# A change to a kernel

A Trainium2 kernel in raw Bass. Each change is traced through the code before it is run; then its result is given, and at the end why.

## The inputs

From the reference program:

~~~python
kernel_name = 'mk_decoder_postln_d1_seqx_r8_2612d7'
~~~

The reference program's inputs, by name, type and shape:

~~~text
x: float32 [128, 64, 128]
ctx_1024: float32 [128, 64, 128]
mask_BxS2_ik0: int32 [128, 64]
L0_attn_ln1_g: float32 [128]
L0_attn_ln1_b: float32 [128]
L0_attn_wq: float32 [128, 128]
L0_attn_wk: float32 [128, 128]
L0_attn_wv: float32 [128, 128]
L0_attn_wo: float32 [128, 128]
L0_attn_ln2_g: float32 [128]
L0_attn_ln2_b: float32 [128]
L0_attn_w1: float32 [128, 512]
L0_attn_w2: float32 [512, 128]
L0_xattn_WQ: float32 [128, 128]
L0_xattn_WK: float32 [128, 128]
L0_xattn_WV: float32 [128, 128]
L0_xattn_WO: float32 [128, 128]
L0_ffn_cond: float32 [4, 512, 64]
L0_ffn_mask: float32 [4, 512]
L0_ffn_W_shared: float32 [128, 128]
L0_ffn_W_expert: float32 [128, 128]
L0_ffn_W_gate: float32 [128, 7]
L0_ffn_bias: float32 [128]
~~~

## The kernel

This version passes the check below. Parts that the changes do not touch are left out, as marked.

~~~python
from contextlib import ExitStack
import numpy as np
import concourse.bass as bass
from concourse import mybir
F32 = mybir.dt.float32
BF16 = mybir.dt.bfloat16
I32 = mybir.dt.int32
I8 = mybir.dt.int8
ALU = mybir.AluOpType
ACT = mybir.ActivationFunctionType
AX = mybir.AxisListType
P = 128
B, S, D = 128, 64, 128
H = 16
DH = D // H
FF = 512
NF = FF // P
NT = B * S // P
TG = 4
NG = NT // TG
GW = TG * P
HV = DH + 1
HH = H // 2
FH = D // 2
QB = 4
QW = P // QB
HDMA = 5
ARENA = 2 * HH * GW
# ... lines 29 to 31 left out
MOE_BANK = [5, 4, 6, 5]
EPS = 1e-5
DEN_EPS = 1e-6
# ... lines 35 to 41 stand in the diff
        return es.enter_context(nc.sbuf_tensor(name, shape, dt))
    def pb(name, shape, dt=F32):
        return es.enter_context(nc.psum_tensor(name, shape, dt))
    def sem(name):
        return es.enter_context(nc.semaphore(name))
    x_tiles = x.rearrange("(n p) d -> p n d", p=P)
    out_tiles = out.rearrange("(n p) d -> p n d", p=P)
    with es:
        X = sb("X", [P, NT, D])
        X1 = sb("X1", [P, NT, D])
# ... lines 52 to 59 left out
        w_xo = sb("w_xo", [P, D])
        w_moe = sb("w_moe", [P, 2 * D + NE])
        affine = sb("affine", [P, 4])
# ... lines 63 to 74 stand in the diff
        stats = sb("stats", [P, TG, 6])
        mv = [sb(f"mv{i}", [P, TG, 2]) for i in range(2)]
        veps = sb("veps", [P, TG])
# ... lines 78 to 92 left out
        hT = [sb(f"hT{i}", [P, GW]) for i in range(2)]
        att = [sb(f"att{i}", [P, TG, D]) for i in range(2)]
        attT = sb("attT", [P, GW])
        proj_sb = [sb(f"proj_sb{i}", [P, TG, D]) for i in range(2)]
        den = sb("den", [P, 2, TG * HH])
        rec = sb("rec", [P, 2, TG * HH])
        lev = [sb(f"lev{f}", [P, GW], I8) for f in range(NF)]
# ... lines 100 to 115 stand in the diff
        top_e = sb("top_e", [P, TG, TOPW])
        top_z = sb("top_z", [P, TG])
        top_p = sb("top_p", [P, TG, 2])
# ... lines 119 to 121 left out
        with ExitStack() as early_memory:
            arena = early_memory.enter_context(nc.sbuf_tensor("arena", [P, ARENA], F32))
        k_exp = [sb(f"k_exp{i}", [P, HH, GW]) for i in range(2)]
        used = 0
        def part(*shape):
            nonlocal used
            size = int(np.prod(shape))
            used += size
            flat = arena[:, used - size:used]
            names = "abc"[:len(shape)]
            if len(shape) == 1:
                return flat
            return flat.rearrange(f"p ({' '.join(names)}) -> p {' '.join(names)}",
                                  **{n: d for n, d in zip(names, shape)})
        expqk = [part(2, GW) for _ in range(2)]
        phi_q = [part(GW) for _ in range(2)]
        phi_k = [part(TG, D) for _ in range(2)]
        v_ext = [part(TG, H * HV) for _ in range(2)]
        kv_m = [part(2, TG, HH * HV) for _ in range(2)]
        pair = [pb(f"pair{i}", [P, 2, 512]) for i in range(4)]
        def bank(i):
            return pair[i // 2][:, i % 2, :]
        w1_loaded, w_loaded = sem("w1_loaded"), sem("w_loaded")
        x_loaded = [sem(f"x_loaded{i}") for i in range(2)]
        ctx_loaded = [sem(f"ctx_loaded{i}") for i in range(2)]
        out_stored = sem("out_stored")
        const_step, const_ready, const_dve = sem("const_step"), sem("const_ready"), sem("const_dve")
        passed = {e.engine: sem(f"passed_{n}") for n, e in
                  (("act", nc.scalar), ("dve", nc.vector), ("pool", nc.gpsimd), ("sp", nc.sync))}
        class Norm:
            def __init__(self, name):
                self.stats, self.mv, self.eps, self.rstd, self.offs, self.done = (
                    sem(f"{name}_{n}") for n in ("stats", "mv", "eps", "rstd", "offs", "done"))
        ln1, ln2, ln_a, ln_b, ln_c = (Norm(n) for n in ("ln1", "ln2", "ln_a", "ln_b", "ln_c"))
        xn_xposed, hT_ready = sem("xn_xposed"), sem("hT_ready")
        q_done, kv_done = sem("q_done"), sem("kv_done")
        expq_ready, expk_ready, v_ready = sem("expq_ready"), sem("expk_ready"), sem("v_ready")
        negq_ready, mink_ready = sem("negq_ready"), sem("mink_ready")
        phiq_ready, phik_ready = sem("phiq_ready"), sem("phik_ready")
        kvsum_done, kvm_ready, num_done = sem("kvsum_done"), sem("kvm_ready"), sem("num_done")
        den_ready, rec_ready, att_ready = sem("den_ready"), sem("rec_ready"), sem("att_ready")
        att_xposed, attT_ready, proj_done = sem("att_xposed"), sem("attT_ready"), sem("proj_done")
        projsb_ready = sem("projsb_ready")
        x1_ready, xs_ready = sem("x1_ready"), sem("xs_ready")
        h2_xposed, h2T_ready = sem("h2_xposed"), sem("h2T_ready")
        up_done, gel_ready = sem("up_done"), sem("gel_ready")
        lev_even, lev_odd = sem("lev_even"), sem("lev_odd")
        down_done, ysum_ready = sem("down_done"), sem("ysum_ready")
        y_copied, y_xposed, yT_ready = sem("y_copied"), sem("y_xposed"), sem("yT_ready")
        xq_done, xk_done, q_ready, k_ready = (sem(n) for n in
            ("xq_done", "xk_done", "q_ready", "k_ready"))
# ... lines 173 to 179 stand in the diff
        future_ready = sem("future_ready")
        xrec_ready, xatt_ready, xatt_xposed, xattT_ready = (sem(n) for n in
            ("xrec_ready", "xatt_ready", "xatt_xposed", "xattT_ready"))
        xproj_done, y1_ready, y2_xposed, y2T_ready, bias_ready = (sem(n) for n in
            ("xproj_done", "y1_ready", "y2_xposed", "y2T_ready", "bias_ready"))
        moe_done, moe_ready = sem("moe_done"), sem("moe_ready")
        top_ready, topd_ready, tope_ready, gate_step, osum_ready = (sem(n) for n in
            ("top_ready", "topd_ready", "tope_ready", "gate_step", "osum_ready"))
        block = es.enter_context(nc.Block())
        def after(eng, semaphore, count):
            if not isinstance(count, int) or count > 0:
                eng.wait_ge(semaphore, count)
        def apart(eng):
            eng.sem_inc(passed[eng.engine])
        def early(s):
            return isinstance(s, int) and s < 0
# ... lines 196 to 200 left out
        def exists(g):
            return not isinstance(g, int) or 0 <= g < NG
        def up_bank(s, f):
            return (6, 7, 2, 3)[f] if s == 0 else 2 + f
        def shifted(n, half):
            return 3 * (n // 2) + (3 if n % 2 else half + 1)
        def probability_rows(n):
            return s_early[n // 2 % 2] if n % 2 else s_late
# ... lines 209 to 238 left out
        def ln_rows_pool(pool, ln, g, rows, outs, mv, negm, rstd):
# ... lines 240 to 244 left out
            for t in range(TG):
                last = nc.gpsimd.tensor_scalar(outs(t), rows(t), negm[:, t:t + 1], rstd[:, t:t + 1],
                                               ALU.add, ALU.mult)
            last.then_inc(ln.done, 1)
        def ln_rows_act(act, ln, g, rows, outs, rstd, offs):
            act.wait_ge(ln.offs, g * 2 + 2)
            apart(act)
            for t in range(TG):
                last = nc.scalar.activation(outs(t), rows(t), ACT.Identity, bias=offs[:, t:t + 1],
                                            scale=rstd[:, t:t + 1])
            last.then_inc(ln.done, 1)
        def ln_rows(dve, ln, g, rows, outs, mv, rstd):
            dve.wait_ge(ln.rstd, g + 1)
            for t in range(TG):
                last = nc.vector.tensor_scalar(outs(t), rows(t), mv[:, t, 0:1], rstd[:, t:t + 1],
                                               ALU.subtract, ALU.mult)
            last.then_inc(ln.done, 1)
        weights1_sp = [(w_kv[:, 0:D], wk), (w_kv[:, D:2 * D], wv), (w_o[:, :], wo)]
        weights1_act = [(affine[:, 0:1], ln1_g), (affine[:, 1:2], ln1_b), (w_q[:, :], wq)]
        weights = [(affine[:, 2:3], ln2_g), (affine[:, 3:4], ln2_b), (w_1[:, :], w1),
                   (w_2[:, :, :], w2.rearrange("(f p) d -> p f d", p=P)),
                   (w_xq[:, :], xq), (w_xk[:, :], xk), (w_xv[:, :], xv), (w_xo[:, :], xo),
                   (w_moe[:, 0:D], w_shared_t), (w_moe[:, D:2 * D], w_expert_t),
                   (w_moe[:, 2 * D:], w_gate), (bias_bc[:, :], bias.partition_broadcast(P)),
                   (mask_i[:, :], mask)]
# ... lines 270 to 272 left out
        def _(sp):
            def load_x(g, p):
                sp.dma_start(X[:, tiles(g), :], x_tiles[:, tiles(g), :]).then_inc(x_loaded[p], 16)
# ... lines 276 to 281 stand in the diff
            load_x(0, 0)
            for dst, src in weights1_sp:
                sp.dma_start(dst, src).then_inc(w1_loaded, 16)
            load_x(1, 1)
            for dst, src in weights:
                sp.dma_start(dst, src).then_inc(w_loaded, 16)
            for g in range(2, NG):
# ... lines 289 to 294 stand in the diff
                after(sp, s_done, g * TG - TG)
                if isinstance(g, int) and g < 2:
                    sp.wait_ge(zeroed, g + 1)
                for b in range(2):
                    for h in range(HDMA):
                        rows = slice(b * S + h * DH, b * S + (h + 1) * DH)
                        sp.dma_start(k_exp[q][rows, h, :], k_sb[rows, :])\
                            .then_inc(kexp_loaded[q], 16)
            def phase3(s, p):
                if exists(s + 1):
                    spread_k(s + 1, 1 - p)
# ... lines 306 to 311 stand in the diff
            sp.wait_ge(out_stored, 16 * NG)
        @block.gpsimd
        def _(pool):
            count = 0
            def const(op):
                nonlocal count
                count += 1
                op.then_inc(const_step, 1)
                pool.wait_ge(const_step, count)
# ... lines 321 to 335 left out
            const(nc.gpsimd.memset(ident[:, :], 0.0))
            const(select(out=ident[:, :], in_=ident[:, :], compare_op=ALU.not_equal, fill=1.0,
                         base=0, pattern=[[-1, P]], channel_multiplier=1))
            const(nc.gpsimd.memset(head_mask[:, :, :], 1.0))
            for b in range(2):
                m = head_mask[b * FH:(b + 1) * FH, :, :]
                const(select(out=m, in_=m, compare_op=ALU.is_ge, fill=0.0, base=0,
                             pattern=[[-DH, HH], [0, HV]], channel_multiplier=1))
                const(select(out=m, in_=m, compare_op=ALU.is_ge, fill=0.0, base=DH - 1,
                             pattern=[[DH, HH], [0, HV]], channel_multiplier=-1))
            for i in range(2):
                heads = v_ext[i].rearrange("p t (h e) -> p t h e", e=HV)
# ... lines 348 to 354 stand in the diff
                const(select(out=m, in_=m, compare_op=ALU.is_ge, fill=0.0, base=0,
# ... lines 356 to 361 stand in the diff
            for i in range(2):
# ... lines 363 to 368 stand in the diff
                if exists(s - 2):
                    r = s - 2
                    pool.wait_ge(projsb_ready, r + 1)
                    apart(pool)
# ... lines 373 to 388 left out
            def copy_y(g, p):
# ... lines 390 to 392 left out
                apart(pool)
                nc.gpsimd.tensor_copy(y_in[p][:, :, :], X[:, tiles(g), :]).then_inc(y_copied, 1)
            def spread_k(g, q, heads):
                for h in heads:
                    last = nc.gpsimd.tensor_scalar(k_exp[q][:, h, :], k_sb[:, :],
                                                   half_mask[:, h:h + 1], 0.0, ALU.mult, ALU.add)
                return last
# ... lines 400 to 413 stand in the diff
                if exists(s + 2) and not early(s):
                    copy_y(s + 2, p)
                g, q = s + 1, 1 - p
                if exists(g):
                    pool.wait_ge(k_ready, g + 1)
                    after(pool, s_done, g * TG - TG)
                    spread_k(g, q, range(HDMA, HH)).then_inc(kexp_ready, 1)
                if exists(s - 2):
                    pool.wait_ge(moe_ready, (s - 1) * TG)
                    nc.gpsimd.tensor_tensor(moe_out[p][:, :, 0:D], moe_out[p][:, :, 0:D],
                                            bias_bc[:, :].unsqueeze(1).broadcast_to([P, TG, D]),
                                            ALU.add).then_inc(bias_ready, 1)
                if exists(s - 1):
                    r = s - 1
                    ln_deviation(pool, ln_b, r, mv_b, veps_b, rstd_b[0])
# ... lines 429 to 434 stand in the diff
                    ln_rows_pool(pool, ln_c, o, lambda t: moe_out[p][:, t, 0:D],
                                 lambda t: X[:, o * TG + t, :], mv_c, negm_c, rstd_c)
                if exists(s + 1) and not early(s):
                    future_keys(2 * s + 2)
            pipeline(pool, phase1, last=NG)
            phase2(0, 0)
            phase1(NG + 1, 1)
            phase2(1, 1)
            pool.wait_ge(x1_ready, NG)
            for s in range(2):
# ... lines 445 to 447 left out
            copy_y(1, 1)
            phase2(NG - 1, 1)
            pool.wait_ge(w_loaded, ALL_WEIGHTS)
            phase3(-1, 1)
            phase2(NG, 0)
            future_keys(0)
            pool.wait_ge(ln_a.done, NG)
            pipeline(pool, phase3, first=0, last=NG + 1)
        @block.scalar
        def _(act):
            for dst, src in weights1_act:
                act.dma_start(dst, src).then_inc(w1_loaded, 16)
            nc.scalar.preload_act_table(ACT.Exp)
            def rows_h(g, p):
                act.wait_ge(xn_xposed, g + 1)
                after(act, q_done, g - 1)
                nc.scalar.activation(hT[p][:, :], bank(0), ACT.Identity, bias=affine[:, 1:2],
                                     scale=affine[:, 0:1]).then_inc(hT_ready, 1)
            def rows_h2(g, p):
# ... lines 467 to 471 left out
                nc.scalar.activation(hT[p][:, :], bank(0), ACT.Identity, bias=affine[:, 3:4],
# ... lines 473 to 476 left out
            def phase1(s, p):
                g, q, r = s + 1, 1 - p, s - 1
                if exists(s - 2):
                    act.wait_ge(proj_done, s - 1)
                    after(act, x1_ready, s - 3)
                    nc.scalar.activation(proj_sb[p][:, :, :].rearrange("p t d -> p (t d)"), bank(1),
                                         ACT.Copy).then_inc(projsb_ready, 1)
                if exists(r):
                    act.wait_ge(att_xposed, r + 1)
                    after(act, proj_done, r)
                    nc.scalar.activation(attT[:, :], bank(0), ACT.Copy).then_inc(attT_ready, 1)
# ... lines 488 to 511 left out
            def quantise_even(s, f):
                act.wait_ge(up_done, s * NF + f + 1)
                after(act, gel_ready, s * NF - NF + f + 1)
                nc.scalar.activation(lev[f][:, :], bank(up_bank(s, f)), ACT.Copy, scale=1.0 / QSTEP)\
# ... lines 516 to 520 left out
            def phase2(s, p):
                g, q = s + 1, 1 - p
                if exists(s):
# ... lines 524 to 526 left out
                    after(act, down_done, s - 1)
# ... lines 528 to 535 left out
                if exists(s):
                    gelu(s, p, NF - 2)
                    gelu(s, p, NF - 1)
# ... lines 539 to 553 stand in the diff
                nc.scalar.activation(moe_out[p][:, t, 0:2 * D + NE],
                                     bank(MOE_BANK[t])[:, 0:2 * D + NE], ACT.Copy)\
                    .then_inc(moe_ready, 1)
            def phase3(s, p, slots=range(TG)):
                nxt, prev, q = s + 1, s - 1, 1 - p
                for t in slots:
                    if t == 0 and exists(s - 2):
                        collect((s - 2) * TG + TG - 1, TG - 1, p)
                    if t == 0 and exists(nxt):
                        act.wait_ge(y_xposed, nxt + 1)
                        after(act, xq_done, nxt)
                        nc.scalar.activation(yT[:, :], bank(4), ACT.Copy).then_inc(yT_ready, 1)
                    if exists(s):
                        copy_pT(s * TG + t, t % 2)
                    if t == 0 and exists(nxt):
# ... lines 569 to 572 left out
                        nc.scalar.activation(k_sb[:, :], bank(5), ACT.Copy).then_inc(k_ready, 1)
# ... lines 574 to 577 left out
                    if t == 0 and exists(prev):
                        act.wait_ge(xatt_xposed, prev + 1)
                        after(act, xproj_done, prev)
                        nc.scalar.activation(attT[:, :], bank(6), ACT.Copy).then_inc(xattT_ready, 1)
                    if t == TG - 1 and exists(prev):
                        act.wait_ge(y2_xposed, prev + 1)
                        after(act, moe_done, prev * TG)
                        nc.scalar.activation(y2T[:, :], bank(6), ACT.Copy).then_inc(y2T_ready, 1)
# ... lines 586 to 590 left out
                    if t == 1 and exists(nxt):
                        act.wait_ge(xq_done, nxt + 1)
                        after(act, s_done, nxt * TG - TG)
                        nc.scalar.activation(qT[q][:, :], bank(4), ACT.Copy).then_inc(q_ready, 1)
                    if t == 2 and exists(nxt):
                        after(act, pv_done, nxt * TG - TG)
                        act.wait_ge(xv_done, nxt + 1)
                        for h in range(2):
                            rows = slice(h * S, (h + 1) * S)
                            last = nc.scalar.activation(
                                v2[q][rows, :, :, h, 0:DH],
                                bank(4)[rows, :].rearrange("p (b i e) -> p b i e", i=HH, e=DH),
                                ACT.Copy)
                        last.then_inc(v2_ready, 1)
# ... lines 605 to 607 left out
            quantise_even(0, 0)
            phase1(NG, 0)
            quantise_even(0, 2)
# ... lines 611 to 617 stand in the diff
            phase3(-1, 1, slots=range(2, TG))
            phase2(NG + 1, 1)
            act.wait_ge(down_done, NG)
            pipeline(act, phase3, first=0, last=NG + 1)
        @block.vector
        def _(dve):
# ... lines 624 to 628 left out
                statistics1(g, g)
            dve.wait_ge(const_ready, 1)
            def constants():
# ... lines 632 to 644 stand in the diff
                used = (ln1.done, NG - 1 + g) if g < 2 else (ln2.done, g - 1)
                dve.wait_ge(ln1.mv, NG)
                ln_statistics(dve, ln2, g, lambda t: X1[:, g * TG + t, :], stats, mv[p], *used)
# ... lines 648 to 650 left out
            def kv_sum(s, p):
                dve.wait_ge(kvsum_done, s + 1)
                after(dve, num_done, s - 1)
                nc.vector.tensor_tensor(
                    kv_m[p],
                    pair[1][:, :, 0:TG * HH * HV].rearrange("p b (t c) -> p b t c", t=TG),
                    head_mask[:, :, :].rearrange("p h e -> p (h e)").unsqueeze(1).unsqueeze(1)
                    .broadcast_to([P, 2, TG, HH * HV]), ALU.mult).then_inc(kvm_ready, 1)
            def attend(s, p):
                dve.wait_ge(num_done, s + 1)
                after(dve, att_xposed, s - 1)
                src = pair[2][:, :, 0:TG * HH * HV].rearrange("p a (c e) -> p a c e", e=HV)
                nc.vector.tensor_scalar(den[:, :, :], src[:, :, :, DH], DEN_EPS, None, ALU.add)\
# ... lines 664 to 667 left out
                for a in range(2):
                    last = nc.vector.tensor_tensor(
                        att[p][:, :, FH * a:FH * (a + 1)].rearrange("p t (h e) -> p t h e", e=DH),
                        src[:, a, :, 0:DH].rearrange("p (t h) e -> p t h e", t=TG),
                        rec[:, a, :].rearrange("p (t h) -> p t h", t=TG).unsqueeze(3)
# ... lines 673 to 707 left out
            def phase2(s, p):
# ... lines 709 to 719 left out
                if exists(r):
                    dve.wait_ge(down_done, r + 1)
                    dve.wait_ge(xs_ready, r + 1)
                    nc.vector.tensor_tensor(X[:, tiles(r), :], X[:, tiles(r), :],
                                            bank(6 + q).rearrange("p (t d) -> p t d", d=D), ALU.add)\
# ... lines 725 to 728 left out
            def xattend(n, p, t):
                dve.wait_ge(pv_done, n + 1)
                src = bank(7)[:, 0:H * HV].rearrange("p (h e) -> p h e", e=HV)
                nc.vector.reciprocal(rec[:, 0, 0:H], src[:, :, DH]).then_inc(xrec_ready, 1)
                dve.wait_ge(xrec_ready, n + 1)
                nc.vector.tensor_tensor(att[p][:, t, :].rearrange("p (h e) -> p h e", e=DH),
                                        src[:, :, 0:DH],
                                        rec[:, 0, 0:H].unsqueeze(2).broadcast_to([P, H, DH]),
                                        ALU.mult).then_inc(xatt_ready, 1)
            def shift(n, par):
                dve.wait_ge(s_done, n + 1)
                width = QW if n % 2 else S
                scores = pair[par][:, :, 0:HH * width].rearrange("p a (h k) -> p a h k", k=width)
                nc.vector.tensor_reduce(neg_max[par][:, :].rearrange("p (a h) -> p a h", a=2), scores,
# ... lines 743 to 752 stand in the diff
                    for half in range(2):
                        heads = slice(HH * half, HH * (half + 1))
                        nc.vector.tensor_tensor(
                            rows[:, heads, :], scores[:, half, :, :],
                            neg_max[par][:, heads].unsqueeze(2).broadcast_to([P, HH, S]),
                            ALU.add).then_inc(sub_ready, 1)
            def gate_top(g, p):
                apart(dve)
# ... lines 761 to 766 left out
                nc.vector.tensor_tensor(top[:, :, :], top[:, :, :],
                                        top_z[:, :].unsqueeze(2).broadcast_to([P, TG, TOPW]),
                                        ALU.subtract).then_inc(topd_ready, 1)
            def gate_weights(g):
# ... lines 771 to 779 left out
                chain(nc.vector.tensor_tensor(top_p[:, :, :], top_e[:, :, 0:2],
                                              top_s[:, :].unsqueeze(2).broadcast_to([P, TG, 2]),
                                              ALU.mult))
                chain(nc.vector.tensor_reduce(top_z[:, :], top_p[:, :, :], AX.X, ALU.add))
                chain(nc.vector.reciprocal(top_s[:, :], top_z[:, :]))
                chain(nc.vector.tensor_tensor(top_w[:, :, :], top_p[:, :, :],
                                              top_s[:, :].unsqueeze(2).broadcast_to([P, TG, 2]),
                                              ALU.mult))
                chain(nc.vector.tensor_reduce(top_sum[:, :], top_w[:, :, :], AX.X, ALU.add))
            def mixture(g, p):
                dve.wait_ge(bias_ready, g + 1)
                for t in range(TG):
                    last = nc.vector.scalar_tensor_tensor(
                        moe_out[p][:, t, 0:D], moe_out[p][:, t, D:2 * D], top_sum[:, t:t + 1],
                        moe_out[p][:, t, 0:D], ALU.mult, ALU.add)
                last.then_inc(osum_ready, 1)
                dve.wait_ge(osum_ready, g + 1)
                ln_statistics(dve, ln_c, g, lambda t: moe_out[p][:, t, 0:D], stats_c, mv_c,
                              ln_c.offs, g)
            def phase3(s, p, slots=range(TG)):
                prev, old, q = s - 1, s - 2, 1 - p
                for t in slots:
                    if exists(s) if t < TG - 1 else exists(s + 1):
                        shift(s * TG + t + 1, (t + 1) % 2)
                    if t == 1 and exists(prev):
                        dve.wait_ge(xproj_done, prev + 1)
                        nc.vector.tensor_tensor(X[:, tiles(prev), :], X[:, tiles(prev), :],
                                                bank(6).rearrange("p (t d) -> p t d", d=D), ALU.add)\
# ... lines 808 to 832 left out
        def _(pe):
# ... lines 834 to 839 left out
            def kv_products(s, p):
# ... lines 841 to 843 left out
                for t in range(TG):
                    for half in range(2):
                        feats = slice(half * FH, (half + 1) * FH)
                        for b in range(2):
                            rows = slice(b * S, (b + 1) * S)
# ... lines 849 to 938 left out
            def phase2(s, p, blocks=range(NF)):
# ... lines 940 to 943 left out
                for t in range(TG):
                    if t == 2 and exists(g):
                        xpose_rows2(g, q)
                    if exists(r):
# ... lines 948 to 950 left out
                        for f in range(NF):
                            last = nc.tensor.matmul(bank(6 + q)[:, P * t:P * (t + 1)],
                                                    gel[:, q, f, P * t:P * (t + 1)], w_2[:, f, :],
                                                    start=(f == 0), stop=(f == NF - 1))
                if exists(r):
                    last.then_inc(down_done, 1)
            def scores(n, t, p):
                after(pe, pT_ready, n - 1)
                first, width = (0, QW) if n % 2 else (QW, S)
                for half in range(2):
                    rows = slice(half * FH, (half + 1) * FH)
                    for b in range(QB):
                        batch = (t // 2 * QB + b) * S
                        keys = k_exp[p][rows, :, batch:batch + width]
                        nc.tensor.matmul(pair[t % 2][b * QW:(b + 1) * QW, half, 0:HH * width],
                                         qT[p][rows, batch + first:batch + first + QW], keys,
                                         start=True, stop=False)
                for half in range(2):
                    rows = slice(half * FH, half * FH + QW)
                    future = causal_bf[rows, :].rearrange("p (h k) -> p h k", k=S)[:, :, S - width:]
                    for b in range(QB):
                        last = nc.tensor.matmul(pair[t % 2][b * QW:(b + 1) * QW, half, 0:HH * width],
                                                ident_bf[rows, rows], future,
                                                start=False, stop=True)
# ... lines 975 to 991 stand in the diff
                            bank(7)[b * QW:(b + 1) * QW, 2 * HV * i:2 * HV * (i + 1)],
                            pT[t % 2][:, P * i + b * QW:P * i + (b + 1) * QW],
                            v2[p][:, t // 2 * QB + b, i, :, :].rearrange("p h e -> p (h e)"),
                            start=True, stop=True)
                last.then_inc(pv_done, 1)
            def project_qk(src, w, dst, done):
                nc.tensor.matmul(dst, w[:, :], src[:, :], start=True, stop=True).then_inc(done, 1)
            def project_v(q):
                for u in range(2 * TG):
                    for h in range(2):
                        last = nc.tensor.matmul(bank(4)[h * S:(h + 1) * S, FH * u:FH * (u + 1)],
                                                cT[q][:, S * u:S * (u + 1)],
                                                w_xv[:, FH * h:FH * (h + 1)],
                                                start=True, stop=True)
                last.then_inc(xv_done, 1)
            def moe(g, t):
                nc.tensor.matmul(bank(MOE_BANK[t])[:, 0:2 * D + NE], y2T[:, P * t:P * (t + 1)],
                                 w_moe[:, :], start=True, stop=True).then_inc(moe_done, 1)
            def phase3(s, p, slots=range(TG)):
                g, q, r = s + 1, 1 - p, s - 1
                for t in slots:
                    if t < TG - 1 and exists(s):
                        scores(s * TG + t + 1, t + 1, p)
# ... lines 1015 to 1042 left out
                    if t == 0 and exists(g):
# ... lines 1044 to 1046 left out
                        project_qk(cT[q], w_xk, bank(5), xk_done)
                    if t == 0 and exists(r):
                        pe.wait_ge(xatt_ready, r * TG + TG)
                        after(pe, moe_ready, (s - 1) * TG - 1)
                        for u in range(TG):
                            tokens = bank(6).rearrange("p (c b w q) -> p c w b q", b=QB, w=2, q=QW)
                            last = nc.tensor.transpose(tokens[:, u // 2, 1 - u % 2, :, :],
                                                       att[q][:, u, :], ident[:, :])
                        last.then_inc(xatt_xposed, 1)
                    if t == 1 and exists(g):
                        pe.wait_ge(yT_ready, g + 1)
                        project_qk(yT, w_xq, bank(4), xq_done)
                    if exists(s):
                        if t == 0:
                            pe.wait_ge(v2_ready, s + 1)
                        weigh_values(s * TG + t, t, p)
                    if t == 3 and exists(r):
                        pe.wait_ge(y2T_ready, r + 1)
                        if exists(g):
                            pe.wait_ge(v2_ready, g + 1)
# ... lines 1067 to 1071 left out
            pe.wait_ge(attT_ready, NG)
            phase2(1, 1, blocks=(2, 3))
            pipeline(pe, phase2, first=2, last=NG - 1)
# ... lines 1075 to 1099 stand in the diff
        a[n] = a[n].T
    a["L0_xattn_WV"] = a["L0_xattn_WV"].reshape(width, H // 2, 2, DH).transpose(0, 2, 1, 3) \
        .reshape(width, width)
    nc = bacc.Bacc("TRN2", target_bir_lowering=False, num_devices=1)
    arrays, args = {}, []
    for n in _ORDER:
        v = np.ascontiguousarray(a[n])
# ... lines 1107 to 1109 left out
    args.append(nc.dram_tensor("out_rows", (tokens, width), F32, kind="ExternalOutput").ap())
    decoder_layer(nc, *args)
    r = run_bass_kernel_spmd(nc, [arrays], core_ids=[0])
    return r.results[0]["out_rows"].reshape(inputs["x"].shape)
~~~

## The check

Each version is built for the chip and then run in the instruction-level simulator with its race detector on. The run must end, and the outputs must be finite and agree with the reference within bounds. A version can fail by a data race, a semaphore race, a deadlock, NaN or inf, wrong values, a read of memory that it has not written, or a refusal by the build. The simulator fills memory that was never written with NaN and refuses most reads of bytes that still belong to an earlier tile.

## Change 1, to the kernel above

~~~diff
--- before.py
+++ after.py
@@ -35,7 +35,7 @@
 QSTEP = 0.1
 NEG = -2.0 ** 32
 LOWEST = -3.0e38
-def decoder_layer(nc, x, ctx, mask, ln1_g, ln1_b, wq, wk, wv, wo, ln2_g, ln2_b, w1, w2,
+def decoder_layer(nc, x, ctx, mask, mask_early, ln1_g, ln1_b, wq, wk, wv, wo, ln2_g, ln2_b, w1, w2,
                   xq, xk, xv, xo, w_shared_t, w_expert_t, w_gate, bias, out):
     es = ExitStack()
     def sb(name, shape, dt=F32):
@@ -63,12 +63,13 @@
         bias_bc = sb("bias_bc", [P, D])
         mask_i = sb("mask_i", [P, NT], I32)
         row_scale = sb("row_scale", [P, NT])
-        row_masked = sb("row_masked", [P, NT])
+        late_key = sb("late_key", [P, 1])
+        mask_rows = [sb(f"mask_rows{i}", [P, 2, P], I32) for i in range(2)]
+        future = [sb(f"future{i}", [P, P]) for i in range(2)]
         ident = sb("ident", [P, P])
         ident_bf = sb("ident_bf", [P, P], BF16)
         head_mask = sb("head_mask", [P, HH, HV])
         half_mask = sb("half_mask", [P, HH])
-        causal = sb("causal", [P, HH, S])
         causal_bf = sb("causal_bf", [P, HH * S], BF16)
         minus_half = sb("minus_half", [P, TG])
         minus_one = sb("minus_one", [P, TG])
@@ -100,16 +101,18 @@
         gel = sb("gel", [P, 2, NF, GW])
         big = gel[:, :, :, :].rearrange("p q f n -> p (q f n)")
         s_late = big[:, 0:1024]
-        s_early = [big[:, 1024:2048], sb("s_early1", [P, H * S])[:, :]]
-        pT = [big[:, 2048 + 1024 * i:2048 + 1024 * (i + 1)] for i in range(2)]
+        s_early = [big[:, 1024 + 512 * i:1024 + 512 * (i + 1)] for i in range(2)]
+        pT = [big[:, 2048:3072], big[:, 3072:3584]]
         cT = [sb(f"cT{i}", [P, GW]) for i in range(2)]
         y_in = xn
         yT = hT[0]
         qT = [sb(f"qT{i}", [P, GW]) for i in range(2)]
         k_sb = sb("k_sb", [P, GW])
         v2 = [sb(f"v2{i}", [P, 2 * TG, HH, 2, HV]) for i in range(2)]
+        v4 = [sb(f"v4{i}", [P, 2 * TG, QB, QB, HV]) for i in range(2)]
         neg_max = [sb(f"neg_max{i}", [P, H]) for i in range(2)]
         y2 = sb("y2", [P, TG, D])
+        causal = y2[:, :, :].rearrange("p t d -> p (t d)").rearrange("p (h k) -> p h k", k=S)
         y2T = sb("y2T", [P, GW])
         moe_out = [sb(f"moe_out{i}", [P, TG, 2 * D + TOPW]) for i in range(2)]
         top = sb("top", [P, TG, TOPW])
@@ -173,7 +176,8 @@
         zeroed = sem("zeroed")
         kexp_ready = sem("kexp_ready")
         kexp_loaded = [sem(f"kexp_loaded{i}") for i in range(2)]
-        xv_done, v2_ready = sem("xv_done"), sem("v2_ready")
+        xv_done, v2_ready, v4_ready = sem("xv_done"), sem("v2_ready"), sem("v4_ready")
+        mask_loaded = [sem(f"mask_loaded{i}") for i in range(2)]
         s_done, max_ready, sub_ready, exp_ready = (sem(n) for n in
             ("s_done", "max_ready", "sub_ready", "exp_ready"))
         p_xposed, pT_ready, pv_done = sem("p_xposed"), sem("pT_ready"), sem("pv_done")
@@ -276,6 +280,10 @@
             def load_ctx(g, p):
                 sp.dma_start(cT[p][:, :], ctx[:, GW * g:GW * (g + 1)])\
                     .then_inc(ctx_loaded[p], 16)
+            def load_mask(g, p):
+                src = mask_early[2 * g:2 * g + 2, :].rearrange("n p -> (n p)")
+                sp.dma_start(mask_rows[p][:, :, :].rearrange("p n q -> p (n q)"),
+                             src.partition_broadcast(P)).then_inc(mask_loaded[p], 16)
             def store(g):
                 sp.wait_ge(ln_c.done, g + 1)
                 sp.dma_start(out_tiles[:, tiles(g), :], X[:, tiles(g), :]).then_inc(out_stored, 16)
@@ -289,6 +297,7 @@
                 sp.wait_ge(x_loaded[g % 2], g // 2 * 16)
                 load_x(g, g % 2)
             load_ctx(0, 0)
+            load_mask(0, 0)
             def spread_k(g, q):
                 sp.wait_ge(k_ready, g + 1)
                 apart(sp)
@@ -306,6 +315,9 @@
                 if exists(s + 2):
                     after(sp, xv_done, s + 1)
                     load_ctx(s + 2, p)
+                if exists(s + 1) and s >= 0:
+                    after(sp, future_ready, 2 * s)
+                    load_mask(s + 1, 1 - p)
                 if exists(s - 2):
                     store(s - 2)
             pipeline(sp, phase3, last=NG + 1)
@@ -348,7 +360,8 @@
                 const(nc.gpsimd.memset(heads[:, :, :, DH:HV], 1.0))
                 pool.sem_inc(const_ready)
                 rows1(i, i)
-            const(nc.gpsimd.memset(causal[:, :, :], 0.0))
+            const(nc.gpsimd.memset(causal, 0.0))
+            const(nc.gpsimd.memset(late_key[:, :], 0.0))
             const(nc.gpsimd.memset(half_mask[:, :], 1.0))
             for b in range(2):
                 m = half_mask[b * S:(b + 1) * S, :]
@@ -356,6 +369,7 @@
                              pattern=[[-DH, HH]], channel_multiplier=1))
                 const(select(out=m, in_=m, compare_op=ALU.is_ge, fill=0.0, base=DH - 1,
                              pattern=[[DH, HH]], channel_multiplier=-1))
+                nc.gpsimd.memset(late_key[b * S + QW:(b + 1) * S, :], 1.0)
                 c = causal[b * S:(b + 1) * S, :, :]
                 const(select(out=c, in_=c, compare_op=ALU.is_ge, fill=NEG, base=S - QW,
                              pattern=[[0, HH], [-1, S]], channel_multiplier=1))
@@ -363,6 +377,9 @@
                 const(nc.gpsimd.memset(v2[i][:, :, :, :, :], 0.0))
                 for h in range(2):
                     const(nc.gpsimd.memset(v2[i][h * S:(h + 1) * S, :, :, h, DH:HV], 1.0))
+                const(nc.gpsimd.memset(v4[i][:, :, :, :, :], 0.0))
+                for j in range(QB):
+                    const(nc.gpsimd.memset(v4[i][j * QW:(j + 1) * QW, :, :, j, DH:HV], 1.0))
                 const(nc.gpsimd.memset(moe_out[i][:, :, 2 * D + NE:], LOWEST))
             pool.sem_inc(const_ready)
             def phase1(s, p):
@@ -400,14 +417,22 @@
             def zero(buffer):
                 nc.gpsimd.memset(buffer[:, 0:HDMA, :], 0.0).then_inc(zeroed, 1)
             def future_keys(m):
-                if m < 2:
-                    pool.wait_ge(const_dve, 5)
-                    pool.wait_ge(down_done, NG)
-                else:
-                    pool.wait_ge(p_xposed, 2 * m - 2)
-                rows = s_early[m % 2].rearrange("p (h k) -> p h k", k=S)[:, :, QW:]
-                nc.gpsimd.tensor_copy(rows, row_masked[:, 2 * m + 1:2 * m + 2].unsqueeze(2)
-                                      .broadcast_to([P, H, S - QW])).then_inc(future_ready, 1)
+                g = m // 2
+                pool.wait_ge(mask_loaded[g % 2], g // 2 * 16 + 16)
+                after(pool, pv_done, 2 * m - 2)
+                nc.gpsimd.tensor_scalar(future[m % 2][:, :], mask_rows[g % 2][:, m % 2, :], 0.0,
+                                        late_key[:, 0:1], ALU.not_equal, ALU.mult)\
+                    .then_inc(future_ready, 1)
+            def spread_v(g, q):
+                pool.wait_ge(v2_ready, g + 1)
+                heads = v2[q].rearrange("p u (i j) h e -> p u i j h e", j=2)
+                for j in range(2):
+                    for h in range(2):
+                        slot = 2 * j + h
+                        last = nc.gpsimd.tensor_copy(
+                            v4[q][slot * QW:(slot + 1) * QW, :, :, slot, 0:DH],
+                            heads[h * S:h * S + QW, :, :, j, h, 0:DH])
+                last.then_inc(v4_ready, 1)
             def phase3(s, p):
                 if exists(s):
                     future_keys(2 * s + 1)
@@ -429,6 +454,8 @@
                     after(pool, y2_xposed, r)
                     ln_rows_pool(pool, ln_b, r, lambda t: X[:, r * TG + t, :],
                                  lambda t: y2[:, t, :], mv_b, negm_b, rstd_b[0])
+                if exists(g):
+                    spread_v(g, q)
                 if exists(s - 2):
                     o = s - 2
                     ln_deviation(pool, ln_c, o, mv_c, veps_c, rstd_c)
@@ -539,15 +566,16 @@
             def probabilities(n):
                 for half in range(1 if n % 2 else 2):
                     act.wait_ge(sub_ready, shifted(n, half))
-                    rows = probability_rows(n).rearrange("p (h k) -> p h k", k=S)
-                    part = rows[:, :, 0:QW] if n % 2 else rows[:, HH * half:HH * (half + 1), :]
+                    rows = probability_rows(n)
+                    part = rows if n % 2 else rows[:, GW * half:GW * (half + 1)]
                     nc.scalar.activation(part, part, ACT.Exp, scale=row_scale[:, n:n + 1])\
                         .then_inc(exp_ready, 1)
             def copy_pT(n, par):
                 act.wait_ge(p_xposed, n + 1)
                 after(act, pv_done, n - 1)
-                nc.scalar.activation(pT[par], pair[par][:, :, :].rearrange("p a c -> p (a c)"),
-                                     ACT.Copy).then_inc(pT_ready, 1)
+                flat = pair[par][:, :, :].rearrange("p a c -> p (a c)")
+                nc.scalar.activation(pT[par], flat[:, 0:GW] if n % 2 else flat, ACT.Copy)\
+                    .then_inc(pT_ready, 1)
             def collect(n, t, p):
                 act.wait_ge(moe_done, n + 1)
                 after(act, ln_c.done, n // TG - 1)
@@ -611,7 +639,7 @@
             phase1(NG + 1, 1)
             pipeline(act, phase2, first=0, last=NG - 1)
             nc.scalar.preload_act_table(ACT.Exp)
-            act.wait_ge(const_dve, 5)
+            act.wait_ge(const_dve, 4)
             act.wait_ge(const_ready, 3)
             phase3(-1, 1, slots=(0, 1))
             phase2(NG, 0)
@@ -632,13 +660,11 @@
                 dve.wait_ge(w_loaded, ALL_WEIGHTS)
                 nc.vector.tensor_scalar(row_scale[:, :], mask_i[:, :], 0.0, float(DH) ** -0.5,
                                         ALU.is_equal, ALU.mult).then_inc(const_dve, 1)
-                nc.vector.tensor_scalar(row_masked[:, :], mask_i[:, :], 0.0, None,
-                                        ALU.not_equal).then_inc(const_dve, 1)
                 dve.wait_ge(const_ready, 3)
                 nc.vector.tensor_copy(ident_bf[:, :], ident[:, :]).then_inc(const_dve, 1)
                 nc.vector.tensor_tensor(w_moe[:, 0:D], w_moe[:, 0:D], ident[:, :], ALU.add)\
                     .then_inc(const_dve, 1)
-                nc.vector.tensor_copy(causal_bf[:, :], causal[:, :, :].rearrange("p h k -> p (h k)"))\
+                nc.vector.tensor_copy(causal_bf[:, :], causal.rearrange("p h k -> p (h k)"))\
                     .then_inc(const_dve, 1)
             def statistics2(g, p):
                 dve.wait_ge(x1_ready, g + 1)
@@ -743,10 +769,10 @@
                                         AX.X, ALU.max, negate=True).then_inc(max_ready, 1)
                 dve.wait_ge(max_ready, n + 1)
                 after(dve, p_xposed, n - 3 if n % 2 else n - 1)
-                rows = probability_rows(n).rearrange("p (h k) -> p h k", k=S)
+                rows = probability_rows(n).rearrange("p (h k) -> p h k", k=width)
                 if n % 2:
                     nc.vector.tensor_tensor(
-                        rows.rearrange("p (a h) k -> p a h k", a=2)[:, :, :, 0:QW], scores,
+                        rows.rearrange("p (a h) k -> p a h k", a=2), scores,
                         neg_max[par][:, :].rearrange("p (a h) -> p a h", a=2).unsqueeze(3)
                         .broadcast_to([P, 2, HH, QW]), ALU.add).then_inc(sub_ready, 1)
                 else:
@@ -975,17 +1001,33 @@
                 last.then_inc(s_done, 1)
             def turn_probabilities(n, t):
                 flat = pair[t % 2][:, :, :].rearrange("p a c -> p (a c)")
-                for i in range(HH):
+                for i in range(HH // 2 if n % 2 else HH):
                     if i % (HH // 2) == 0:
                         pe.wait_ge(exp_ready, shifted(n, 2 * i // HH))
-                    if i == 0 and n % 2:
-                        pe.wait_ge(future_ready, n // 2 + 1)
                     last = nc.tensor.transpose(flat[:, P * i:P * (i + 1)],
                                                probability_rows(n)[:, P * i:P * (i + 1)], ident[:, :])
                 last.then_inc(p_xposed, 1)
             def weigh_values(n, t, p):
                 pe.wait_ge(pT_ready, n + 1)
                 after(pe, xatt_ready, n)
+                if n % 2:
+                    pe.wait_ge(v4_ready, n // TG + 1)
+                    for i in range(QB):
+                        for b in range(QB):
+                            nc.tensor.matmul(
+                                bank(7)[b * QW:(b + 1) * QW, QB * HV * i:QB * HV * (i + 1)],
+                                pT[1][:, P * i + b * QW:P * i + (b + 1) * QW],
+                                v4[p][:, t // 2 * QB + b, i, :, :].rearrange("p h e -> p (h e)"),
+                                start=True, stop=False)
+                    pe.wait_ge(future_ready, n // 2 + 1)
+                    for b in range(QB):
+                        last = nc.tensor.matmul(
+                            bank(7)[b * QW:(b + 1) * QW, 0:H * HV],
+                            future[n // 2 % 2][:, b * QW:(b + 1) * QW],
+                            v2[p][:, t // 2 * QB + b, :, :, :].rearrange("p i h e -> p (i h e)"),
+                            start=False, stop=True)
+                    last.then_inc(pv_done, 1)
+                    return
                 for i in range(HH):
                     for b in range(QB):
                         last = nc.tensor.matmul(
@@ -1075,25 +1117,26 @@
             pe.wait_ge(lev_even, 2 * NG)
             pe.wait_ge(lev_odd, 2 * NG)
             pe.wait_ge(const_ready, 3)
-            pe.wait_ge(const_dve, 5)
+            pe.wait_ge(const_dve, 4)
             phase3(-1, 1, slots=(0, 1))
             phase2(NG, 0)
             phase3(-1, 1, slots=range(2, TG))
             pe.wait_ge(ysum_ready, NG)
             pipeline(pe, phase3, first=0, last=NG + 1)
-_ORDER = ["x", "ctx_1024", "mask_BxS2_ik0", "L0_attn_ln1_g", "L0_attn_ln1_b", "L0_attn_wq",
+_ORDER = ["x", "ctx_1024", "mask_BxS2_ik0", "mask_early", "L0_attn_ln1_g", "L0_attn_ln1_b", "L0_attn_wq",
           "L0_attn_wk", "L0_attn_wv", "L0_attn_wo", "L0_attn_ln2_g", "L0_attn_ln2_b",
           "L0_attn_w1", "L0_attn_w2", "L0_xattn_WQ", "L0_xattn_WK", "L0_xattn_WV", "L0_xattn_WO",
           "L0_ffn_W_shared", "L0_ffn_W_expert", "L0_ffn_W_gate", "L0_ffn_bias"]
 def kernel(**inputs):
     import concourse.bacc as bacc
     from concourse.bass_utils import run_bass_kernel_spmd
-    a = {n: np.asarray(inputs[n]) for n in _ORDER}
+    a = {n: np.asarray(v) for n, v in inputs.items()}
     tokens, width = a["x"].shape[0] * a["x"].shape[1], a["x"].shape[2]
     a["x"] = a["x"].reshape(tokens, width)
     a["ctx_1024"] = a["ctx_1024"].reshape(tokens, width).T
-    a["mask_BxS2_ik0"] = a["mask_BxS2_ik0"].reshape(-1, QB, 2, QW)[:, :, ::-1, :] \
-        .transpose(1, 3, 0, 2).reshape(P, tokens // P)
+    mask = a["mask_BxS2_ik0"].reshape(-1, QB, 2, QW)
+    a["mask_BxS2_ik0"] = mask[:, :, ::-1, :].transpose(1, 3, 0, 2).reshape(P, tokens // P)
+    a["mask_early"] = mask[:, :, 0, :].reshape(-1, P)
     for n in ("L0_attn_ln1_g", "L0_attn_ln1_b", "L0_attn_ln2_g", "L0_attn_ln2_b"):
         a[n] = a[n].reshape(width, 1)
     for n in ("L0_ffn_W_shared", "L0_ffn_W_expert"):
~~~

### Trace

1. The hunks in order.
- Signature: adds `mask_early`.
- SBUF: drops `row_masked`, `causal` and `s_early1`. Adds `late_key`, `mask_rows`, `future` and `v4`. `causal` becomes a view of `y2`. `s_early` and `pT[1]` shrink to 512 columns inside `big`.
- Semaphores: `v4_ready` and `mask_loaded` are added; the `const_dve` total goes from 5 to 4.
- SP: `load_mask`.
- Pool constants: `late_key`, the `v4` zeros and its ones columns.
- Pool: `future_keys` is rewritten and `spread_v` added.
- ACT: for odd n `probabilities` takes its rows whole and `copy_pT` is narrowed.
- DVE: `shift` uses k=width.
- PE: `turn_probabilities` does 4 transposes for odd n. `weigh_values` gets an odd branch over bank 7.
- Host: `mask_early` is built.

2. Sizes. DH=8, HV=9, H=16, NT=64, NG=16. `big` has 2*4*512 = 4096 columns. `s_late` takes 0..1023, `s_early` 1024..1535 and 1536..2047, `pT[0]` 2048..3071, `pT[1]` 3072..3583. These are disjoint. Each `v4` is 8*4*4*9*4 = 4608 bytes, two are 9216; `mask_rows` adds 2048 and `future` 1024. Removed are 4096 + 2048 + 256. Growth is about 6 KiB, and the total cannot be formed because buffers are left out.

3. `causal` over `y2`: is it overwritten before `causal_bf` is copied? `y2` is written by Pool in `phase3` with r = s-1 >= 0, thus from s=1. PE waits `const_dve` 4 before any phase 3 work, and the s=1 norm depends on attention results from PE. The four remaining increments are `row_scale`, `ident_bf`, `w_moe` and `causal_bf`. The count agrees and the copy comes before the reuse.

4. `late_key`: `memset(late_key[b * S + QW:...], 1.0)` carries no increment. The zero memset before it goes through `const` and is waited for. Later `const` operations on Pool are waited for too, and the reader touches the same partitions as the writer, so each Q7 core serves its own share in order. Rows 32..63 and 96..127 hold 1. That is initialised before `future_keys(0)`.

5. Mask rows. `mask[:, :, 0, :]` gives 32 rows of (b, q) for early queries. `load_mask(g)` takes rows 2g and 2g+1, and `future_keys(m)` uses g=m//2 and row m%2. For m=0 the wait is 16 on `mask_loaded[0]`; for m=4, g=2, it is 32 on `mask_loaded[0]`. SP loads group s+1 after `future_ready` 2s: at s=1, group 2 replaces group 0 after m=0,1 are done. At s=15 no group 16 exists. Reuse of `future[m%2]` needs n=2m-3 finished, and `pv_done` 2m-2 says so. Both sides hold. The I32 input, 0.0 immediate and F32 [P,1] scalar lie in SBUF, which Pool can read.

6. `spread_v(g, q)`: at g=2 it overwrites `v4[0]`, last read by group 0. `v2_ready` 3 comes from ACT after `pv_done` nxt*TG-TG = 4, which covers group 0. ACT rewriting `v2[0]` for g=2 waits `pv_done` 4, and n=3 needed `v4_ready` 1, so the Pool reads of group 0 are over. Heads: slot = 2j+h in block i, from v2 pair 2i+j, is head 4i+2j+h; the transpose of columns P*i holds heads 4i..4i+3 by 32 keys. The maps match.

7. Could Pool block? In `phase3(-1, 1)` it now waits `v2_ready` 1, which ACT gives in slot 2, after its `phase2(NG, 0)`. Pool's own `phase2(NG, 0)` comes later. The visible parts of ACT's `phase2(NG)` need nothing from it, and PE waits `ysum_ready` NG only after slots 2 and 3. Some deciding lines are left out, so no cycle is shown.

8. Odd branch of `weigh_values`, n=1. Does the accumulation hold in bank 7? The lines are, for i then b, `bank(7)[b * QW:(b + 1) * QW, QB * HV * i:QB * HV * (i + 1)]` with `start=True, stop=False`. Then the matmul on `bank(7)[b * QW:..., 0:H * HV]` has `start=False, stop=True`. Each b is one 32-partition quadrant. Column blocks are 0..35, 36..71, 72..107, 108..143.

9. The Trainium skill's "PSUM — Partial Sum Buffer" says that a starting matmul clears the written bits of the whole 2 KiB bank on the quadrants it writes, not only of its own columns. Quadrant 0 by hand:
- i=0 starts: bits clear, then 0..35 set.
- i=1 starts: all clear, then 36..71 set.
- i=2 starts: only 72..107 set.
- i=3 starts: only 108..143 set.
The data of 0..107 stays but its bits are clear.

10. The `future` matmul then writes columns 0..143 without start. By the same page it adds where a bit is set and overwrites where it is clear. Columns 108..143 get the right sum. Columns 0..107, heads 0 to 11, receive only the future product, and the weighted values are lost. The same happens in quadrants 1 to 3 and at every odd n, n=63 included.

11. What do the lost columns hold? `future` is (mask != 0) * late_key. For an unmasked query the column is all zeros, so numerator and denominator both become 0.0. `xattend` does `nc.vector.reciprocal(rec[:, 0, 0:H], src[:, :, DH])` with no epsilon, giving inf, then multiplies 0 by inf: NaN in `att`. A masked query has finite sums over the late 32 keys only, which are wrong too. The mask values are drawn elsewhere, but a `row_scale` with a nonzero factor for mask 0 shows unmasked queries are the ordinary case.

12. Is the even path affected? Its matmuls all have `start=True, stop=True` on disjoint columns and nothing accumulates afterwards, so clearing is harmless. The `scores` groups use one start per bank and quadrant before the causal add, so they hold.

13. Odd width elsewhere: `copy_pT` moves 512 columns into `pT[1]`, and `turn_probabilities` waits `shifted(n, 0)` at i=0 and `shifted(n, 1)` = the same value at i=4, which is no longer reached. `rows` with k=32 makes 16*32 = 512. These agree.

14. Weighing: no race or cycle is visible. The certain fault is the bank-wide clear by i=1..3 before the accumulating `future` matmul. It acts on every schedule at n=1: on the values, inf from the reciprocal and NaN in `att` for unmasked early queries. Finite wrong values in masked rows come second. Space and the hidden phase 2 waits remain smaller risks. The forecast is non-finite values.

Verdict before the run: it produces NaN or inf (chance of passing: 6 in 100).

### Result

The version was refused by the build.

~~~text
AssertionError: tensor_scalar on nc.gpsimd: op0=not_equal and op1=mult must each be one of bypass, add, subtract, mult, max, min, is_equal, is_gt, is_ge, is_le, is_lt, the Pool engine's TENSOR_SCALAR op set (neuron-cc: NCC_IXCG966 "Instruction engine check failed (Pool)"; a bit-vector op pair is a Vector-engine-only form there, NCC_IBIR766). not_equal and the bit-vector ops run on nc.vector.tensor_scalar; divide, pow, mod and abs_max on neither engine's tensor_scalar
  line 1154, in kernel: decoder_layer(nc, *args)
  line 325, in decoder_layer: @block.gpsimd
  line 480, in _: future_keys(0)
  line 423, in future_keys: nc.gpsimd.tensor_scalar(future[m % 2][:, :], mask_rows[g % 2][:, m % 2, :], 0.0,
~~~

## Trying a fix

The message says that `nc.gpsimd.tensor_scalar` takes no `not_equal` as `op0`. Its lines 423 and 480 place it in the new `future_keys`, first traced by `future_keys(0)`; the failing line is the one pairing `ALU.not_equal` with `ALU.mult`. A repair that keeps this `tensor_scalar` on Pool has to give (mask != 0) * late_key with listed ops. `is_equal` with 0.0 gives e; then e `is_lt` late_key is 1 only for e=0, late_key=1. This keeps Pool and `future_ready` unchanged. No other printed Pool `tensor_scalar` uses `not_equal`. Steps 8 to 10 name a second fault, never reached: each `start=True` block of `weigh_values` clears the bank's written bits in its quadrant. Only i=0 may start; later blocks find clear bits, overwrite their own columns, and the `future` product adds everywhere.

~~~diff
--- before.py
+++ after.py
@@ -422,5 +422,5 @@
                 after(pool, pv_done, 2 * m - 2)
                 nc.gpsimd.tensor_scalar(future[m % 2][:, :], mask_rows[g % 2][:, m % 2, :], 0.0,
-                                        late_key[:, 0:1], ALU.not_equal, ALU.mult)\
+                                        late_key[:, 0:1], ALU.is_equal, ALU.is_lt)\
                     .then_inc(future_ready, 1)
             def spread_v(g, q):
@@ -1019,5 +1019,5 @@
                                 pT[1][:, P * i + b * QW:P * i + (b + 1) * QW],
                                 v4[p][:, t // 2 * QB + b, i, :, :].rearrange("p h e -> p (h e)"),
-                                start=True, stop=False)
+                                start=(i == 0), stop=False)
                     pe.wait_ge(future_ready, n // 2 + 1)
                     for b in range(QB):
~~~

Both compare ops are in the printed list, and the four cases of e and late_key match the old product for every mask value. With one start per quadrant, columns 0 to 143 all keep their bits for the final product. No semaphore count or buffer size moves. What remains is what the early refusal hid: likely waits in left-out phase 2 lines, and the access patterns of `spread_v` in the run. A pass is somewhat likelier than not. Chance of passing: 75 in 100.

The patched version failed with a data race.

~~~text
RaceCondition: Serialization hazard (Pool instruction with Q7 core 0 writing SBUF partitions 32-47 then Pool instruction with Q7 core 2 writing SBUF partitions 32-47): the earlier instruction is Pool instruction #36 and engine Pool is only synchronized with Pool instructions through #35 when the current instruction issues; two Q7 cores both reading, or both writing, the same 16 SBUF partitions at the same time can corrupt data and hang the Pool engine (seen on trn2 hardware). Make the Pool engine wait for the earlier instruction's completion before it issues the current one.
Earlier instruction:
I-461 :  PL Memset wait:S[const_step]>=14 out=[dt.float32@late_key_set+32:[[1, 32], [1, 1]]] mode=Const constant=1065353216 
Current instruction:
[cut]
~~~

### A second try, on top of the first

The build fault of the first try is gone; a race that it hid now shows. In the message, Pool #36, the `late_key` memset at partition 32, has no increment, and Pool is synchronized only through #35. Cores count from the operand's start: core 0 serves 32 to 47 there, core 2 in the current instruction, cut but likely the following select on `causal`. `const` supplies the missing wait. Step 4 counted cores wrongly. `spread_v` repeats the slip: its copies use cores 0 and 1 at starts 0 to 96, between Pool work over all partitions. Before them Pool needs its last increment, `ln_b.done` s when group s-1 exists, otherwise `kexp_ready` g+1; after them, `v4_ready` g+1. Among the four copies, each 16 partitions keep one core. The printed `v4` memsets already use `const`.

~~~diff
--- before.py
+++ after.py
@@ -370,5 +370,5 @@
                 const(select(out=m, in_=m, compare_op=ALU.is_ge, fill=0.0, base=DH - 1,
                              pattern=[[DH, HH]], channel_multiplier=-1))
-                nc.gpsimd.memset(late_key[b * S + QW:(b + 1) * S, :], 1.0)
+                const(nc.gpsimd.memset(late_key[b * S + QW:(b + 1) * S, :], 1.0))
                 c = causal[b * S:(b + 1) * S, :, :]
                 const(select(out=c, in_=c, compare_op=ALU.is_ge, fill=NEG, base=S - QW,
@@ -434,4 +434,5 @@
                             heads[h * S:h * S + QW, :, :, j, h, 0:DH])
                 last.then_inc(v4_ready, 1)
+                pool.wait_ge(v4_ready, g + 1)
             def phase3(s, p):
                 if exists(s):
@@ -456,4 +457,8 @@
                                  lambda t: y2[:, t, :], mv_b, negm_b, rstd_b[0])
                 if exists(g):
+                    if exists(s - 1):
+                        pool.wait_ge(ln_b.done, s)
+                    else:
+                        pool.wait_ge(kexp_ready, g + 1)
                     spread_v(g, q)
                 if exists(s - 2):
~~~

Each partial Pool write or read is now fenced on both sides by an increment that Pool itself has already issued, so these waits add no cycle. The `const` total grows on `const_step` only, which `const` counts itself. Risks are an increment of `ln_b.done` or `kexp_ready` in a left-out line, a race over `future` or `v4`, and hidden phase 2 waits. The build got past space and access patterns, so a pass is likelier. Chance of passing: 76 in 100.

The patched version passed the check.

The run confirms the five edits of the two tries together; none was run alone, and the patched version was not run on a chip. The patch cures the faults and gives up overlap between Pool cores around the memset and `spread_v`. "Each partial Pool write or read is now fenced on both sides" is false: the four copies share one fence and rely on the same core serving the same partitions. That no left-out line increments `ln_b.done` or `kexp_ready` was assumed.

## Why change 1 failed

The build accepts a Pool `tensor_scalar` only when both operations are in the set that its refusal lists. Before the change `nc.vector.tensor_scalar` made the comparison into `row_masked`, and Pool only copied it.

The second fault is one of order. Pool cores are counted from each operand's start partition, and program order does not hold one core back for another.

On a chip. The build refuses this version, so no program exists and nothing reaches a chip.

The trace in hindsight. Step 5 went wrong. It closed operand legality with "The I32 input, 0.0 immediate and F32 [P,1] scalar lie in SBUF, which Pool can read" and never asked whether Pool has `ALU.not_equal`. The diff hinted at this: the removed `not_equal` ran on `nc.vector`, while the other Pool `tensor_scalar` calls printed use only `ALU.mult` and `ALU.add`. The exact set stands in the message.

Step 4 was wrong too. It took each core to serve its own partitions, but a memset at `b * S + QW` and an operation from partition 0 give the same partitions to different cores. The waited `const` operations protect the later reader in `future_keys`; they leave the next Pool instruction, issued before any wait on the memset, unprotected. Step 6 checked buffer reuse and the head map of `spread_v`, but not its order against the Pool work around it. Step 14's "no race or cycle is visible" is therefore false: the memset of `late_key` and the `select` after it, which carry the race, are both printed.

Steps 8 to 10 found a separate fault in bank 7. It was mended before any version reached the simulator, so no run shows the values that step 11 predicts. The patched version keeps one start per quadrant.

To carry over. When a change moves a compare or arithmetic instruction from Vector to Pool, check each ALU operation against what Pool's form of that instruction accepts, as well as the memory and dtypes of its operands. When a Pool instruction starts at another partition than the Pool instructions around it, count the cores from each start.
